# A change to a kernel

A Trainium2 kernel in Tile for eight cores. Each change is traced through the code before it is run; then its result is given, and at the end why.

## The inputs

From the reference program:

~~~python
kernel_name = 'mk_macaron_d1_jaxref_r4_291074'
~~~

The reference program's inputs, by name, type and shape, before any split over the cores:

~~~text
L0_attn_hidden_states: bfloat16 [2, 1024, 512]
L0_attn_W_in: bfloat16 [512, 4640]
L0_attn_b_in: bfloat16 [4640]
L0_attn_conv_w: bfloat16 [2560, 4]
L0_attn_conv_b: bfloat16 [2560]
L0_attn_A_log: bfloat16 [32]
L0_attn_D_param: bfloat16 [32]
L0_attn_dt_bias: bfloat16 [32]
L0_attn_norm_w: bfloat16 [2048]
L0_attn_W_out: bfloat16 [2048, 512]
L0_attn_b_out: bfloat16 [512]
L0_attn_mup_vector: bfloat16 [4640]
L0_ffn_gate_w: bfloat16 [8, 512]
L0_ffn_expert_w: bfloat16 [8, 512, 512]
L0_ffn_expert_b: bfloat16 [8, 512]
~~~

## The kernel

This version passes the check below.

~~~python
from concourse import bass, mybir
from concourse.libnrt import (
    PhysicalAddress,
    get_dma_mask_from_physical,
    logical_to_physical_core_id,
)
BF = mybir.dt.bfloat16
F32 = mybir.dt.float32
ACT = mybir.ActivationFunctionType
OP = mybir.AluOpType
EPS = 1e-5
E, D, H = 8, 512, 32
NZ, NX, NCH = 16, 20, 36
def input_shard_spec():
    return {"L0_attn_hidden_states": ("core_a", ("core_b", "hbm"), None)}
def _peer(arm, rank):
    logical = arm.logical - arm.logical % 8 + rank
    phys = logical_to_physical_core_id(logical, arm.node_id_4, trn_type="TRN2")
    return PhysicalAddress.from_phys(phys), get_dma_mask_from_physical(arm.pa.phys, phys)
def _mask_from(arm, rank):
    logical = arm.logical - arm.logical % 8 + rank
    phys = logical_to_physical_core_id(logical, arm.node_id_4, trn_type="TRN2")
    return get_dma_mask_from_physical(phys, arm.pa.phys)
def _bits(m):
    return bin(m).count("1")
def kernel(tc, ins, outs):
    with (
        tc.sbuf_pool(name="const", bufs=1) as cp,
        tc.sbuf_pool(name="big", bufs=1) as bp,
        tc.sbuf_pool(name="work", bufs=2) as wp,
        tc.psum_pool(name="ps", bufs=4) as pp,
    ):
        with tc.manual_schedule(engines={mybir.EngineType.PE}):
            _body(tc, ins, outs, cp, bp, wp, pp)
def _body(tc, ins, outs, cp, bp, wp, pp):
    nc = tc.nc
    out = outs[0]
    v, s, g, t = nc.vector, nc.scalar, nc.gpsimd, nc.tensor
    pid = nc.vector.partition_id()
    count = [0]
    def psum(shape, dt=F32, tag=None):
        if tag is None:
            tag = "my"[count[0] % 2]
            count[0] += 1
        return pp.tile(shape, dt, name="ps_" + tag, tag="ps_" + tag)
    q = nc.sync
    xin = cp.tile([128, 2, D], BF, name="xin")
    for c in range(2):
        q.dma_start(out=xin[:, c], in_=ins["L0_attn_hidden_states"][0, c * 128 : (c + 1) * 128])
    gw8 = cp.tile([8, D], BF, name="gw8")
    q.dma_start(out=gw8[:], in_=ins["L0_ffn_gate_w"][:, :])
    we = bp.tile([128, E, 4, D], BF, name="we")
    def load_expert(e):
        q.dma_start(out=we[:, e], in_=ins["L0_ffn_expert_w"][e].rearrange("(k p) o -> p k o", p=128))
    load_expert(0)
    load_expert(1)
    eb = cp.tile([8, D], BF, name="eb")
    q.dma_start(out=eb[:], in_=ins["L0_ffn_expert_b"][:, :])
    load_expert(2)
    load_expert(3)
    rows = cp.tile([128, 128], BF, name="rows")
    v.memset(rows[:], 0.0)
    ROW_B, ROW_M, ROW_CB, ROW_N = 0, 36, 72, 92
    q.dma_start(out=rows[0:36], in_=ins["L0_attn_b_in"][0:4608].rearrange("(r c) -> r c", c=128))
    q.dma_start(out=rows[36:72], in_=ins["L0_attn_mup_vector"][0:4608].rearrange("(r c) -> r c", c=128))
    q.dma_start(out=rows[72:92], in_=ins["L0_attn_conv_b"][:].rearrange("(r c) -> r c", c=128))
    q.dma_start(out=rows[92:108], in_=ins["L0_attn_norm_w"][:].rearrange("(r c) -> r c", c=128))
    cwr = cp.tile([NX, 128, 4], BF, name="cwr")
    q.dma_start(out=cwr[:], in_=ins["L0_attn_conv_w"][:, :].rearrange("(r c) k -> r c k", c=128))
    load_expert(4)
    load_expert(5)
    hb = cp.tile([128, 5, H], BF, name="hb")
    for i, src in enumerate(
        (
            ins["L0_attn_b_in"][4608:4640],
            ins["L0_attn_mup_vector"][4608:4640],
            ins["L0_attn_dt_bias"][:],
            ins["L0_attn_A_log"][:],
            ins["L0_attn_D_param"][:],
        )
    ):
        q.dma_start(out=hb[:, i], in_=src.partition_broadcast(128))
    load_expert(6)
    load_expert(7)
    w_in = ins["L0_attn_W_in"]
    wx = bp.tile([128, 4, 2592], BF, name="wx")
    for c0, c1 in ((2048, 2592), (0, 512), (512, 1024), (1024, 1536), (1536, 2048)):
        q.dma_start(out=wx[:, :, c0:c1], in_=w_in[:, 2048 + c0 : 2048 + c1].rearrange("(k p) c -> p k c", p=128))
    s.preload_act_table_set("natural_log_exp_and_others")
    gat = bp.tile([128, 7, 2, D], BF, name="gat")
    halo_in = cp.tile([3, D], BF, name="halo_in")
    st_in = bp.tile([128, 3, 512], BF, name="st_in")
    dec_in = cp.tile([128, 2, 8], F32, name="dec_in")
    ident = cp.tile([128, 128], BF, name="ident")
    g.memset(ident[:], 0.0)
    g.affine_select(ident[:], ident[:], [[-1, 128]], OP.not_equal, 1.0, base=0, channel_multiplier=1)
    onesb = cp.tile([128, 128], BF, name="onesb")
    g.memset(onesb[:], 1.0)
    epsc = cp.tile([128, 1], F32, name="epsc")
    g.memset(epsc[:], EPS)
    upper = cp.tile([128, 128], F32, name="upper")
    g.memset(upper[:], 1.0)
    g.affine_select(upper[:], upper[:], [[1, 128]], OP.is_ge, 0.0, base=0, channel_multiplier=-1)
    ones = cp.tile([128, 128], F32, name="ones")
    g.memset(ones[:], 1.0)
    causal = cp.tile([128, 128], BF, name="causal")
    g.memset(causal[:], 0.0)
    g.affine_select(causal[:], causal[:], [[1, 128]], OP.is_ge, -30000.0, base=0, channel_multiplier=-1)
    tri = cp.tile([128, 32], BF, name="tri")
    place = cp.tile([128, 224], BF, name="place")
    g.memset(place[:], 0.0)
    for i in range(4):
        P = slice(i * 32, i * 32 + 32)
        g.tensor_copy(tri[P], causal[P, P])
        g.tensor_copy(place[P, 96:128], ident[P, P])
    mean_w = cp.tile([128, 128], BF, name="mean_w")
    g.memset(mean_w[:], 1.0 / 256)
    sel = cp.tile([128, 4, 32], BF, name="sel")
    g.memset(sel[:], 1.0)
    g.affine_select(sel[:], sel[:], [[-32, 4], [0, 32]], OP.is_ge, 0.0, base=-28, channel_multiplier=1)
    g.affine_select(sel[:], sel[:], [[32, 4], [0, 32]], OP.is_ge, 0.0, base=31, channel_multiplier=-1)
    flags = cp.tile([128, 8, 4], F32, name="flags")
    g.memset(flags[:], 0.0)
    fv = flags[:].rearrange("p (b k) d -> p b k d", b=2)
    g.memset(fv[:, :, 1:, 0], 1.0)
    for d in range(1, 4):
        g.memset(fv[:, :, : 4 - d, d], 1.0)
    pre = bp.tile([128, 2, 560], BF, name="pre")
    g.memset(pre[:], 1.0)
    rpre = pre[:, :, 0:256].rearrange("p c (g s) -> p c g s", s=32)
    lpre = pre[:, :, 256:512].rearrange("p c (g s) -> p c g s", s=32)
    g.memset(lpre[:, :, :, 27:32], 0.0)
    g.memset(rpre[:, :, :, 24:27], -30000.0)
    g.memset(rpre[:, :, :, 27:28], 0.0)
    for r in range(1, 4):
        for pre_, sign in ((lpre, 1), (rpre, -1)):
            ap = pre_[:, :, :, 23 + r]
            g.affine_select(
                ap, ap, [[0, 2], [0, 8]], OP.is_ge, 0.0, base=-32 * r if sign > 0 else 32 * r - 1, channel_multiplier=sign
            )
    g.memset(gat[:], 0.0)
    cc_cm = tc.collective(
        replica_groups=[list(range(8))], shared_outs=[halo_in[:], st_in[:], gat[:], dec_in[:]], sems=7
    )
    cc = cc_cm.__enter__()
    idle = bp.tile([128, 512], BF, name="idle", tag="cfar")
    v.memset(idle[:], 0.0)
    pins = {"six": [], "silu": [], "late": []}
    stage = ["six"]
    def act6(*a, **k):
        i = s.activation(*a, **k)
        pins[stage[0]].append(i.ins)
        return i
    NOSYNC = mybir.DependencyInfo(mybir.DependencyClass.NoSync, mybir.DependencyReason.DATA)
    def table(name, earlier):
        load = s.preload_act_table_set(name)
        for i in earlier:
            tc.add_manual_dep(load.ins, i.name, NOSYNC, reason="table set")
        return load.ins
    def behind(load, ins_list):
        for i in ins_list:
            tc.add_manual_dep(i, load.name, NOSYNC, reason="table set")
    SYNC = mybir.DependencyInfo(mybir.DependencyClass.Sync, mybir.DependencyReason.DATA)
    normed, aggr, rstd, early, copied = [], [], [], [], []
    def layernorm(src, dst):
        with tc.high_priority():
            return _layernorm(src, dst)
    def centred(src, dst):
        with tc.high_priority():
            return _layernorm(src, dst, False)
    def _layernorm(src, dst, scaled=True):
        st = wp.tile([128, 6], F32, name="ln_st")
        i = v.bn_stats(st[:], src)
        if aggr:
            tc.add_manual_dep(i.ins, aggr[-1].ins.name, NOSYNC, reason="chunks in turn")
        mv = wp.tile([128, 2], F32, name="ln_mv")
        aggr.append(v.bn_aggr(mv[:], st[:]))
        if len(copied) == 1:
            tc.add_manual_dep(aggr[-1].ins, copied[0].ins.name, NOSYNC, reason="chunks in turn")
        if not scaled:
            aggr.append(v.tensor_scalar(dst, src, mv[:, 0:1], None, OP.subtract))
        ls = wp.tile([128, 1], F32, name="ln_ls")
        i = act6(ls[:], mv[:, 1:2], ACT.Ln, bias=epsc[:])
        for j in rstd[-1:] + (early if rstd else early[:1]):
            tc.add_manual_dep(i.ins, j.ins.name, NOSYNC, reason="chunks in turn")
        if rstd:
            early.clear()
        rs = wp.tile([128, 1], F32, name="ln_rs")
        rstd.append(act6(rs[:], ls[:], ACT.Exp, scale=-0.5))
        if scaled:
            normed.append(v.tensor_scalar(dst, src, mv[:, 0:1], rs[:], OP.subtract, OP.mult))
        return mv, rs
    def transpose4(dst, src, on_act=False):
        ps = psum([128, 4, 128], BF)
        for k in range(4):
            t.transpose(ps[:, k], src[:, k * 128 : (k + 1) * 128], ident[:])
        if on_act:
            early.append(act6(dst, ps[:], ACT.Copy))
        else:
            copied.append(v.tensor_copy(dst, ps[:]))
    def warm(n):
        for _ in range(n):
            ps = psum([128, 512])
            t.matmul(ps[:], idle[:, :128], idle[:], start=True, stop=True)
    class Moe:
        def __init__(self, c, src, first):
            self.c, self.src, self.first = c, src, first
            self.acc_in = src
            self.gx, self.gbc = gx[:, c], gbc[:, c]
            self.lt = None
        def raw(self):
            self.lt = wp.tile([128, 4, 128], BF, name="moe_lt", tag="bw")
            transpose4(self.lt[:], self.src, on_act=True)
        def inputs(self):
            xh = wp.tile([128, D], BF, name="moe_xh")
            self.mv, self.rs = centred(self.src, xh[:])
            self.hrs = wp.tile([128, 1], F32, name="moe_hrs")
            v.tensor_scalar(self.hrs[:], self.rs[:], 0.5, None, OP.mult)
            self.xh = xh
        def turn(self):
            self.xt = wp.tile([128, 4, 128], BF, name="moe_xt")
            with tc.high_priority():
                transpose4(self.xt[:], self.xh[:])
        def gates(self):
            with tc.high_priority():
                self._gates()
        def _gates(self):
            lt = self.lt or self.xt
            lg = psum([128, 8])
            for k in range(4):
                t.matmul(lg[:], lt[:, k], gwt[:, k], start=k == 0, stop=k == 3)
            if self.first:
                ls = wp.tile([128, 8], F32, name="moe_ls")
                nm = wp.tile([128, 1], F32, name="moe_nm")
                v.tensor_scalar(nm[:], self.mv[:, 0:1], -1.0, None, OP.mult)
                v.scalar_tensor_tensor(ls[:], sgw[:], nm[:], lg[:], OP.mult, OP.add)
            else:
                ls = lg
            top = wp.tile([128, 8], F32, name="moe_top")
            v.max(top[:], ls[:])
            neg = wp.tile([128, 1], F32, name="moe_neg")
            v.tensor_scalar(neg[:], top[:, 0:1], self.rs[:], -1.0, OP.mult, OP.mult)
            ex = wp.tile([128, 8], F32, name="moe_ex")
            act6(ex[:], ls[:], ACT.Exp, bias=neg[:], scale=self.rs[:])
            gt = wp.tile([128, 8], F32, name="moe_gt")
            sm = wp.tile([128, 1], F32, name="moe_sm")
            v.scalar_tensor_tensor(gt[:], ls[:], top[:, 1:2], ex[:], OP.is_ge, OP.mult, accum_out=sm[:])
            rc = wp.tile([128, 1], F32, name="moe_rc")
            v.reciprocal(rc[:], sm[:])
            self.gb = wp.tile([128, 2, 8], BF, name="moe_gb")
            v.tensor_scalar(self.gb[:, 1], gt[:], rc[:], self.hrs[:], OP.mult, OP.mult)
            self.last = v.tensor_scalar(self.gb[:, 0], gt[:], rc[:], 0.5, OP.mult, OP.mult)
            if self.first or self.c == 0:
                self.gt = wp.tile([128, 8], F32, name="moe_gf")
                v.tensor_scalar(self.gt[:], gt[:], rc[:], self.hrs[:], OP.mult, OP.mult)
        def rows(self):
            gp = psum([16, 128], BF)
            t.transpose(gp[:], self.gb[:].rearrange("p a e -> p (a e)"), ident[:])
            self.gtt = wp.tile([16, 128], BF, name="moe_gtt")
            act6(self.gtt[:], gp[:], ACT.Copy)
        def spread(self, es, pool=()):
            n = len(es)
            ps = psum([128, n, 128])
            for j, e in enumerate(es):
                t.matmul(ps[:, j], ident[:16, 8 + e : 9 + e].to_broadcast([16, 128]), self.gtt[:], start=True, stop=True)
            act6(self.gbc[:, es[0] : es[0] + n], ps[:], ACT.Copy)
            for e in es:
                (g if e in pool else v).tensor_tensor(
                    self.gx[:, e], self.xt[:], self.gbc[:, e].unsqueeze(1).to_broadcast([128, 4, 128]), OP.mult
                )
        def gated(self, es, cols=slice(0, D), dst=None, between=None):
            n = cols.stop - cols.start
            ps = psum([128, n])
            t.matmul(ps[:], self.gtt[:8], eb[:, cols], start=True, stop=False)
            for e in es:
                for k in range(4):
                    t.matmul(
                        ps[:], self.gx[:, e, k], we[:, e, k, cols], start=False, stop=e == es[-1] and k == 3,
                    )
                if between and e in between:
                    between[e]()
            v.tensor_tensor(xa[self.c][:, cols] if dst is None else dst, ps[:], self.acc_in[:, cols], OP.add)
        def expert(self, e, hold=False, mid=None):
            ps = psum([128, D])
            for k in range(4):
                t.matmul(ps[:], self.xt[:, k], we[:, e, k], start=k == 0, stop=k == 3)
                if mid and k == 1:
                    mid()
            def evacuate():
                self.evac = v.scalar_tensor_tensor(
                    xa[self.c][:], ps[:], self.gt[:, e : e + 1], self.acc_in, OP.mult, OP.add
                )
                self.acc_in = xa[self.c][:]
            if hold:
                return evacuate
            evacuate()
    xa = [bp.tile([128, D], F32, name="xa%d" % c) for c in range(2)]
    gx = bp.tile([128, 2, E, 4, 128], BF, name="gx", tag="ee")
    gbc = bp.tile([128, 2, E, 128], BF, name="gbc", tag="cdec")
    m1 = [Moe(c, xin[:, c], True) for c in range(2)]
    warm(4)
    gwt = cp.tile([128, 4, 8], BF, name="gwt")
    sgw = cp.tile([128, 8], F32, name="sgw")
    with tc.high_priority():
        m1[0].raw()
        m1[1].raw()
        ps = psum([128, 4, 8], BF)
        for k in range(4):
            t.transpose(ps[:, k], gw8[:, k * 128 : (k + 1) * 128], ident[:8, :8])
        early.append(act6(gwt[:], ps[:], ACT.Copy))
    m1[0].inputs()
    m1[0].turn()
    warm(1)
    with tc.high_priority():
        ps = psum([128, 8])
        for k in range(4):
            t.matmul(ps[:], onesb[:], gwt[:, k], start=k == 0, stop=k == 3)
        early.append(act6(sgw[:], ps[:], ACT.Copy))
    m1[0].gates()
    m1[1].inputs()
    m1[0].expert(0, mid=m1[1].turn)
    m1[1].gates()
    m1[1].expert(0)
    m1[0].expert(1)
    m1[1].expert(1)
    anchor = m1[1].evac.ins.name
    for m in m1:
        m.expert(2)
    m1[1].rows()
    m1[0].rows()
    m1[0].expert(3)
    m1[1].spread(range(4, 8))
    m1[1].expert(3)
    m1[0].spread(range(4, 8))
    def late(i):
        tc.add_manual_dep(i.ins, anchor, NOSYNC, reason="parameters wait")
    m1[1].gated(range(4, 8))
    ps = psum([128, 128], BF)
    t.transpose(ps[:], rows[:], ident[:])
    pv = cp.tile([128, 128], F32, name="pv")
    v.tensor_copy(pv[:], ps[:])
    cwk = cp.tile([NX, 4, 128], BF, name="cwk")
    late(v.tensor_copy(cwk[:], cwr[:].rearrange("r c k -> r k c")))
    ps = psum([128, 4, NX], BF)
    for k in range(4):
        t.transpose(ps[:, k], cwk[:, k], ident[:NX, :NX])
    cw = cp.tile([128, NX, 4], BF, name="cw")
    v.tensor_tensor(
        cw[:],
        ps[:].rearrange("p k r -> p r k"),
        pv[:, ROW_M + NZ : ROW_M + NCH].unsqueeze(2).to_broadcast([128, NX, 4]),
        OP.mult,
    )
    i32 = place[:, 96:128]
    dgb = bp.tile([128, 4, 4, 128], BF, name="dgb")
    for i in range(4):
        g.tensor_tensor(
            dgb[:, i],
            ident[:].unsqueeze(1).to_broadcast([128, 4, 128]),
            cw[:, 16 + i].unsqueeze(2).to_broadcast([128, 4, 128]),
            OP.mult,
        )
    dgx = bp.tile([128, 16, 4, 32], BF, name="dgx")
    for i in range(0, 16, 4):
        g.tensor_tensor(
            dgx[:, i : i + 4].rearrange("p a k c -> p (a k) c"),
            i32.unsqueeze(1).to_broadcast([128, 16, 32]),
            cw[:, i : i + 4].rearrange("p a k -> p (a k)").unsqueeze(2).to_broadcast([128, 16, 32]),
            OP.mult,
        )
    cws = cp.tile([128, NX], F32, name="cws")
    v.tensor_reduce(cws[:], cw[:], mybir.AxisListType.X, OP.add)
    cb = cp.tile([128, NX], F32, name="cb")
    v.tensor_tensor(cb[:], cws[:], pv[:, ROW_B + NZ : ROW_B + NCH], OP.mult)
    v.tensor_tensor(cb[:], cb[:], pv[:, ROW_CB : ROW_CB + NX], OP.add)
    cbx = cp.tile([128, 4, 4], F32, name="cbx")
    for a in range(4):
        for r in range(4):
            g.tensor_copy(
                cbx[a * 32 : a * 32 + 32, :, r].rearrange("p (f u) -> p f u", u=2),
                cb[r * 32 : r * 32 + 32, 0:16].rearrange("p (f a u) -> p f a u", f=2, u=2)[:, :, a],
            )
    zb = cp.tile([128, NZ], F32, name="zb")
    v.tensor_tensor(zb[:], pv[:, ROW_B : ROW_B + NZ], pv[:, ROW_M : ROW_M + NZ], OP.mult)
    vf = cp.tile([128, 4], F32, name="vf")
    late(v.tensor_copy(vf[:], flags[:, bass.ds(pid, 1), :].rearrange("p a d -> p (a d)")))
    vs = vf[:, 1:4]
    vm1 = cp.tile([128, 1], F32, name="vm1")
    v.tensor_scalar(vm1[:], vf[:, 0:1], -1.0, None, OP.add)
    hb0 = cp.tile([128, NX], F32, name="hb0")
    v.tensor_scalar(hb0[:, 0:4], pv[:, ROW_B + NZ + 16 : ROW_B + NCH], vm1[:], None, OP.mult)
    v.tensor_scalar(hb0[:, 4:20], pv[:, ROW_B + NZ : ROW_B + NZ + 16], vm1[:], None, OP.mult)
    bsum = cp.tile([128, 4], F32, name="bsum")
    late(v.tensor_reduce(bsum[:], ident[:].rearrange("p (b q) -> p q b", q=4), mybir.AxisListType.X, OP.add))
    bhi = cp.tile([128, 1], F32, name="bhi")
    late(
        v.tensor_reduce(
            bhi[:], ident[:].rearrange("p (b s) -> p b s", s=32)[:, :, 24:28], mybir.AxisListType.XY, OP.add
        )
    )
    v.tensor_scalar(bsum[:], bsum[:], bhi[:], None, OP.max)
    bmask = bp.tile([128, 4, 128], BF, name="bmask", tag="stAb")
    late(v.tensor_copy(bmask[:], bsum[:].unsqueeze(2).to_broadcast([128, 4, 128])))
    dtb = cp.tile([128, H], F32, name="dtb")
    late(v.tensor_tensor(dtb[:], hb[:, 0], hb[:, 1], OP.mult))
    v.tensor_tensor(dtb[:], dtb[:], hb[:, 2], OP.add)
    nega = cp.tile([128, H], F32, name="nega")
    act6(nega[:], hb[:, 3], ACT.Exp)
    v.tensor_scalar(nega[:], nega[:], -1.0, None, OP.mult)
    xt = bp.tile([128, 4, 262], BF, name="xt")
    XS = (slice(0, 128), slice(131, 259))
    xhs = []
    def norm_chunk(c):
        xh = wp.tile([128, D], BF, name="m_xh", tag="moe_xh")
        layernorm(xa[c][:], xh[:])
        xhs.append(xh)
    def hsmall(name):
        return bp.tile([128, 2, H], F32, name=name)
    lw, dt, dA, lnd, wexp = map(hsmall, ("lw", "dt", "dA", "lnd", "wexp"))
    u, au, ew = map(hsmall, ("u", "au", "ew"))
    cv = bp.tile([128, 2, 2, H], F32, name="cv")
    rem = bp.tile([128, 2, 2, H], F32, name="rem")
    rowsT = bp.tile([128, 2, 2, 2, 128], BF, name="rowsT")
    lT = rowsT[:, :, 0]
    rT = bp.tile([128, 2, 2, 4, 128], BF, name="rT", tag="rT")
    cdec = bp.tile([128, 2, 2, 4, 128], BF, name="cdec", tag="cdec")
    dec = bp.tile([128, 2, 8], F32, name="dec")
    ee = bp.tile([128, 2, 2, 4, 4, 128], BF, name="ee", tag="ee")
    def dt_of(c):
        with tc.high_priority():
            _dt_of(c)
    def _dt_of(c):
        dtp = psum([128, H])
        for k in range(4):
            t.matmul(dtp[:], xt[:, k, XS[c]], wx[:, k, 2560:2592], start=k == 0, stop=k == 3)
        v.tensor_tensor(u[:, c], dtp[:], hb[:, 1], OP.mult)
        v.tensor_tensor(u[:, c], u[:, c], dtb[:], OP.add)
        v.scalar_tensor_tensor(au[:, c], u[:, c], -1.0, u[:, c], OP.mult, OP.max)
        act6(au[:, c], au[:, c], ACT.Exp, scale=-1.0)
        v.tensor_scalar(ew[:, c], au[:, c], 1.0, None, OP.add)
        act6(lw[:, c], ew[:, c], ACT.Ln)
        v.scalar_tensor_tensor(au[:, c], ew[:, c], -1.0, au[:, c], OP.add, OP.subtract)
        v.tensor_tensor(lw[:, c], lw[:, c], au[:, c], OP.subtract)
        v.scalar_tensor_tensor(dt[:, c], u[:, c], 0.0, lw[:, c], OP.max, OP.add)
        v.tensor_tensor(dA[:, c], dt[:, c], nega[:], OP.mult)
        v.tensor_scalar(dA[:, c], dA[:, c], -88.0, None, OP.max)
        v.tensor_scalar(lnd[:, c], dt[:, c], 6e-20, None, OP.max)
        act6(lnd[:, c], lnd[:, c], ACT.Ln)
    def gq(ap):
        return ap.rearrange("p (g q) -> p g q", q=4)
    def cumsum(c):
        with tc.high_priority():
            _cumsum(c)
    def _cumsum(c):
        csp = psum([128, 2, H], tag="m")
        t.matmul(csp[:, 0], upper[:], dA[:, c], start=True, stop=True)
        t.matmul(csp[:, 1], ones[:], dA[:, c], start=True, stop=True)
        v.tensor_copy(cv[:, c, 0], csp[:, 0])
        v.tensor_tensor(cv[:, c, 1], lnd[:, c], csp[:, 0], OP.subtract)
        def part(i):
            return pre[:, c, i * 4 : i * 4 + 536].rearrange("p (w x) -> p w x", w=2)[:, :, 0:256].rearrange(
                "p w (g s) -> p w g s", s=32
            )[:, :, :, 0:4]
        full, left = (x[:, c].rearrange("p w (g q) -> p w g q", q=4) for x in (cv, rem))
        v.tensor_copy(part(0), full)
        v.tensor_tensor(left, full, part(0), OP.subtract)
        v.tensor_copy(part(1), left)
        v.tensor_tensor(left, left, part(1), OP.subtract)
        v.tensor_copy(part(2), left)
        act6(rpre[:, c, :, 28:32], gq(cv[:, c, 0]), ACT.Exp)
        v.tensor_tensor(wexp[:, c], cv[:, c, 1], csp[:, 1], OP.add)
        act6(wexp[:, c], wexp[:, c], ACT.Exp)
    turned = {}
    def turn_rows(c):
        with tc.high_priority():
            _turn_rows(c)
    def _turn_rows(c):
        ps = psum([128, 2, 2, 128], BF, tag="m")
        for hf in range(2):
            t.transpose(ps[:, 0, hf], lpre[:, c, hf * 4 : hf * 4 + 4].rearrange("p a b -> p (a b)"), ident[:])
            t.transpose(ps[:, 1, hf], rpre[:, c, hf * 4 : hf * 4 + 4].rearrange("p a b -> p (a b)"), ident[:])
        v.tensor_copy(rowsT[:, c], ps[:])
        for hf in range(2):
            turned[c] = v.tensor_tensor(
                rT[:, c, hf],
                rowsT[:, c, 1, hf].unsqueeze(1).to_broadcast([128, 4, 128]),
                bmask[:],
                OP.mult,
            )
    def scores(c, hf, tag="y"):
        dps = []
        for q4 in range(4):
            P = slice(q4 * 32, q4 * 32 + 32)
            dps.append(psum([128, 4, 128], tag=tag))
            t.matmul(dps[q4][:], lT[P, c, hf], rT[P, c, hf], start=True, stop=False, skip_group_check=True)
        for b in range(4):
            for q4 in range(4):
                P = slice(q4 * 32, q4 * 32 + 32)
                t.matmul(
                    dps[q4][:, :, b * 32 : b * 32 + 32], place[P, 96 - b * 32 : 224 - b * 32],
                    tri[P].unsqueeze(1).to_broadcast([32, 4, 32]),
                    start=False, stop=b == 3, skip_group_check=True,
                )
        for q4 in range(4):
            act6(ee[:, c, hf, q4], dps[q4][:], ACT.Exp)
    xb = bp.tile([128, NX, 259], BF, name="xb")
    order = [16, 17, 18, 19] + list(range(16))
    def wx_tile(i, k):
        return wx[:, k, order[i] * 128 : order[i] * 128 + 128]
    def proj_b(i, mid=None):
        ps = psum([128, 4, 128], tag="m")
        for j in range(4):
            for k in range(4):
                t.matmul(ps[:, j], wx_tile(i + j, k), xt[:, k, XS[1]], start=k == 0, stop=k == 3)
            if mid and j == 1:
                mid()
        act6(xb[:, i : i + 4, 131:259], ps[:], ACT.Copy)
    def proj_a(i, tag="m"):
        n = min(3, NX - i)
        ps = psum([128, 3, 131], tag=tag)
        for j in range(n):
            for k in range(4):
                t.matmul(ps[:, j], wx_tile(i + j, k), xt[:, k, 0:131], start=k == 0, stop=k == 3)
        if i < 6:
            act6(xb[:, i : i + n, 3:131], ps[:, :n, 0:128], ACT.Copy)
        else:
            v.tensor_copy(xb[:, i : i + n, 3:131], ps[:, :n, 0:128])
        v.scalar_tensor_tensor(
            xb[:, i : i + n, 0:3], ps[:, :n, 128:131], vf[:, 0:1],
            hb0[:, i : i + n].unsqueeze(2).to_broadcast([128, n, 3]), OP.mult, OP.add,
        )
    norm_chunk(1)
    wz = bp.tile([128, 4, 2048], BF, name="wz")
    for c0 in range(0, 2048, 512):
        i = q.dma_start(out=wz[:, :, c0 : c0 + 512], in_=w_in[:, c0 : c0 + 512].rearrange("(k p) c -> p k c", p=128))
        tc.add_manual_dep(i.ins, normed[-1].ins.name, SYNC, reason="the halo leaves first")
    wo = bp.tile([128, 16, D], BF, name="wo")
    wo_src = ins["L0_attn_W_out"][:, :].rearrange("(t p) o -> p t o", p=128)
    for i in range(0, 16, 8):
        q.dma_start(out=wo[:, i : i + 8], in_=wo_src[:, i : i + 8])
    bo = cp.tile([128, D], BF, name="bo")
    q.dma_start(out=bo[:], in_=ins["L0_attn_b_out"][:].partition_broadcast(128))
    for arm in tc.SwitchCoreId([mybir.EngineType.Pool], n=128):
        me = arm.logical % 8
        pa, mask = _peer(arm, me // 4 * 4 + (me + 1) % 4)
        cc.remote_dma(
            halo_in[:], xhs[0][125:128], remote_sem=cc.sems[0], pid=pa.pnc, routing_id=pa.rid, dma_engine_mask=mask
        )
        cc.wait_inc(
            cc.sems[0], _bits(_mask_from(arm, me // 4 * 4 + (me + 3) % 4)), acquire=[halo_in[:]], expected_ns=2500
        )
    dd = bp.tile([128, 2, 4, 32], BF, name="dd")
    for a in range(4):
        P = slice(a * 32, a * 32 + 32)
        for f in range(2):
            g.tensor_tensor(
                dd[P, f],
                i32[P].unsqueeze(1).to_broadcast([32, 4, 32]),
                hb[P, 4, f * 16 + a * 4 : f * 16 + a * 4 + 4].unsqueeze(2).to_broadcast([32, 4, 32]),
                OP.mult,
            )
    m1[0].gated(range(4, 8), between={6: lambda: transpose4(xt[:, :, XS[1]], xhs[0][:])})
    norm_chunk(0)
    dt_of(1)
    proj_b(0)
    proj_b(4)
    proj_b(8)
    transpose4(xt[:, :, XS[0]], xhs[1][:])
    proj_b(12, lambda: cumsum(1))
    hp = psum([128, 4, 4], BF, tag="m")
    for k in range(4):
        t.transpose(hp[:, k, 0:3], halo_in[:, k * 128 : (k + 1) * 128], ident[:3, :3])
    with tc.high_priority():
        v.tensor_copy(xt[:, :, 128:131], hp[:, :, 0:3])
    dt_of(0)
    proj_b(16)
    turn_rows(1)
    proj_a(0)
    proj_a(3)
    scores(1, 0)
    cumsum(0)
    proj_a(6)
    scores(1, 1)
    turn_rows(0)
    proj_a(9)
    proj_a(12)
    scores(0, 0)
    scores(0, 1, "m")
    proj_a(15, "y")
    proj_a(18, "y")
    to_silu = table("silu_and_others", pins["six"])
    stage[0] = "silu"
    ssd = bp.tile([128, 4 * 2592], BF, name="ssd", tag="wx")
    xtok = ssd[:, 0:4096].rearrange("p (c n) -> p c n", c=2)
    zs = ssd[:, 4096:8192].rearrange("p (c t i) -> p c t i", c=2, t=NZ)
    btok = ssd[:, 8192:8704].rearrange("p (c n) -> p c n", c=2)
    xs = bp.tile([128, NX, 256], BF, name="xs")
    def conv_bc(i):
        ps = psum([128, 2, 256])
        for j in range(2):
            for k in range(4):
                t.matmul(ps[:, j], dgb[:, i + j, k], xb[:, i + j, k : k + 256], start=k == 0, stop=k == 3)
        for j in range(2):
            act6(xs[:, 16 + i + j], ps[:, j], ACT.Silu, bias=cb[:, 16 + i + j : 17 + i + j])
    GR = [slice(i * 32, i * 32 + 32) for i in range(4)]
    def conv_quad(f, u, tag):
        ps = [psum([128, 256], tag=tag) for _ in range(4)]
        for k in range(4):
            for a in range(4):
                for r in range(4):
                    i = f * 8 + 2 * a + u
                    t.matmul(
                        ps[r][GR[a]], dgx[GR[r], i, k], xb[GR[r], 4 + i, k : k + 256],
                        start=k == 0, stop=k == 3, skip_group_check=True,
                    )
        for r in range(4):
            act6(xs[:, f * 8 + u * 4 + r], ps[r][:], ACT.Silu, bias=cbx[:, f * 2 + u, r : r + 1])
    def z_pair(i, tag=None):
        ps = psum([128, 2, 256], tag=tag)
        for j in range(2):
            for k in range(4):
                t.matmul(
                    ps[:, j].rearrange("p (c n) -> p c n", c=2), wz[:, k, (i + j) * 128 : (i + j + 1) * 128],
                    xt[:, k].rearrange("p (c n) -> p c n", c=2)[:, :, 0:128], start=k == 0, stop=k == 3,
                )
        for j in range(2):
            act6(
                zs[:, :, i + j], ps[:, j].rearrange("p (c n) -> p c n", c=2), ACT.Silu,
                scale=pv[:, ROW_M + i + j : ROW_M + i + j + 1], bias=zb[:, i + j : i + j + 1],
            )
    def tok_major(c, tiles, dst):
        ps = psum([128, len(tiles), 128], BF)
        for j, i in enumerate(tiles):
            t.transpose(ps[:, j], xs[:, i, c * 128 : c * 128 + 128], ident[:])
        v.tensor_copy(*(dst(ps) if callable(dst) else (dst, ps[:].rearrange("p a b -> p (a b)"))))
    gs = bp.tile([128, 4, 2, 2, 128], BF, name="gs", tag="dgb")
    def cross():
        gps = [psum([128, 2, 2, 128]) for _ in range(4)]
        for c in range(2):
            for hf in range(2):
                for q4 in range(4):
                    P = slice(q4 * 32, q4 * 32 + 32)
                    sl = slice(c * 128, c * 128 + 128)
                    t.matmul(gps[q4][:, c, hf], xs[P, 16 + hf, sl], xs[P, 18 + hf, sl], start=True, stop=True)
        for q4 in range(4):
            v.tensor_copy(gs[:, q4], gps[q4][:])
    def mix(c):
        return [
            v.tensor_tensor(
                ee[:, c, hf, q4], ee[:, c, hf, q4],
                gs[:, q4, c, hf].unsqueeze(1).to_broadcast([128, 4, 128]), OP.mult,
            )
            for hf in range(2)
            for q4 in range(4)
        ]
    def decays(c):
        for hf in range(2):
            cps = psum([128, 4, 128])
            t.matmul(cps[:], sel[:].rearrange("p a b -> p (a b)"), rT[:, c, hf], start=True, stop=True)
            v.tensor_copy(dec[:, c, hf * 4 : hf * 4 + 4], cps[:, :, 127])
            v.tensor_tensor(
                cdec[:, c, hf], xs[:, 18 + hf, c * 128 : c * 128 + 128].unsqueeze(1).to_broadcast([128, 4, 128]),
                cps[:], OP.mult,
            )
    def xtok_quad(f, u):
        for c in range(2):
            def views(ps):
                o = xtok[:, c, f * 1024 : f * 1024 + 1024].rearrange("p (a x) -> p a x", a=4)
                return (
                    o[:, :, u * 128 : u * 128 + 128].rearrange("p a (r i) -> p r a i", r=4),
                    ps[:].rearrange("p r (a i) -> p r a i", a=4),
                )
            tok_major(c, range(f * 8 + u * 4, f * 8 + u * 4 + 4), views)
    conv_bc(0)
    conv_bc(2)
    z_pair(0)
    conv_quad(0, 0, "m")
    conv_quad(0, 1, "y")
    for c in range(2):
        tok_major(c, (16, 17), btok[:, c])
    decays(1)
    xtok_quad(0, 0)
    conv_quad(1, 0, "m")
    decays(0)
    dsend = bp.tile([128, 8], F32, name="dsend")
    v.tensor_tensor(dsend[:], dec[:, 0], dec[:, 1], OP.mult)
    for arm in tc.SwitchCoreId([mybir.EngineType.Pool], n=128):
        me = arm.logical % 8
        total = 0
        for d in range(1, 3):
            pa, mask = _peer(arm, me // 4 * 4 + (me + 4 - d) % 4)
            cc.remote_dma(
                dec_in[:, d - 1], dsend[:], remote_sem=cc.sems[5], pid=pa.pnc, routing_id=pa.rid, dma_engine_mask=mask
            )
            total += _bits(_mask_from(arm, me // 4 * 4 + (me + d) % 4))
        cc.wait_inc(cc.sems[5], total, acquire=[dec_in[:]], expected_ns=2500)
    wst = bp.tile([128, 3, 8], F32, name="wst")
    v.tensor_scalar(wst[:, 1], dec_in[:, 0], vs[:, 1:2], None, OP.mult)
    v.tensor_scalar(wst[:, 2], dec_in[:, 0], vs[:, 2:3], None, OP.mult)
    v.tensor_tensor(wst[:, 2], wst[:, 2], dec_in[:, 1], OP.mult)
    xtok_quad(0, 1)
    conv_quad(1, 1, "y")
    cross()
    xtok_quad(1, 0)
    z_pair(2)
    xtok_quad(1, 1)
    z_pair(4, "y")
    def xh_tok(c, h):
        return xtok[:, c, h * 64 : h * 64 + 64]
    stAb = bp.tile([128, 8, 64], BF, name="stAb", tag="stAb")
    stsend = bp.tile([128, 3, 512], BF, name="stsend")
    sacc = bp.tile([128, 8, 64], F32, name="sacc")
    def b64(ap):
        return ap.unsqueeze(2).to_broadcast([128, 8, 64])
    bws = []
    for c in range(2):
        bw = wp.tile([128, 8, 4, 32], BF, name="bw")
        weighed = g.tensor_tensor(
            bw[:],
            btok[:, c].rearrange("p (g s) -> p g s", s=32).unsqueeze(2).to_broadcast([128, 8, 4, 32]),
            gq(wexp[:, c]).unsqueeze(3).to_broadcast([128, 8, 4, 32]),
            OP.mult,
        )
        bws.append(bw)
    def state(c):
        ps = psum([128, 8, 64])
        for h in range(H):
            hf, q4, q_ = h // 16, h // 4 % 4, h % 4
            t.matmul(
                ps[q4 * 32 : q4 * 32 + 32, hf * 4 + q_], bws[c][:, h // 4, q_], xh_tok(c, h),
                start=h // 4 < 4 and q_ == 0, stop=True, skip_group_check=True,
            )
        return ps
    sp = [state(0), state(1)]
    with tc.high_priority():
        v.tensor_tensor(sacc[:], sp[0][:], b64(dec[:, 1]), OP.mult)
        v.tensor_tensor(sacc[:], sacc[:], sp[1][:], OP.add)
        act6(stsend[:, 0].rearrange("p (a b) -> p a b", a=8), sacc[:], ACT.Copy, scale=vs[:, 0:1])
        sent = v.tensor_tensor(stsend[:, 1].rearrange("p (a b) -> p a b", a=8), sacc[:], b64(wst[:, 1]), OP.mult)
        g.tensor_tensor(stsend[:, 2].rearrange("p (a b) -> p a b", a=8), sacc[:], b64(wst[:, 2]), OP.mult)
        act6(stAb[:], sp[0][:], ACT.Copy)
    for arm in tc.SwitchCoreId([mybir.EngineType.Pool], n=128):
        me = arm.logical % 8
        total = 0
        for d in range(1, 4):
            pa, mask = _peer(arm, me // 4 * 4 + (me + d) % 4)
            cc.remote_dma(
                st_in[:, d - 1], stsend[:, d - 1], remote_sem=cc.sems[1],
                pid=pa.pnc, routing_id=pa.rid, dma_engine_mask=mask,
            )
            total += _bits(_mask_from(arm, me // 4 * 4 + (me + 4 - d) % 4))
        cc.wait_inc(cc.sems[1], total, acquire=[st_in[:]], expected_ns=3500)
    for i in mix(0):
        tc.add_manual_dep(i.ins, sent.ins.name, NOSYNC, reason="the states leave first")
    cfar = bp.tile([128, 2, 4, 128], BF, name="cfar", tag="cfar")
    far = g.tensor_tensor(
        cfar[:].rearrange("p f q i -> p (f q) i"), cdec[:, 1].rearrange("p f q i -> p (f q) i"),
        dec[:, 0].unsqueeze(2).to_broadcast([128, 8, 128]), OP.mult,
    )
    tc.add_manual_dep(far.ins, weighed.ins.name, NOSYNC, reason="the states first")
    for i in range(6, NZ - 2, 2):
        z_pair(i, "y" if i == 6 else "m")
    def y_out(ys, h):
        hf, q4, q_ = h // 16, h // 4 % 4, h % 4
        return ys[q4][(q_ % 2) * 64 : (q_ % 2) * 64 + 64, hf * 2 + q_ // 2]
    def direct(c, ys):
        sl = slice(c * 128, (c + 1) * 128)
        for hf in range(2):
            for u in range(2):
                for r in range(4):
                    for q4 in range(4):
                        t.matmul(
                            ys[q4][GR[r], hf * 2 + u], dd[GR[q4], hf, 2 * u + r // 2],
                            xs[GR[q4], hf * 8 + u * 4 + r, sl],
                            start=hf == 0 and u == 0, stop=False, skip_group_check=True,
                        )
    def intra(c, ys):
        for q4 in range(4):
            for hf in range(2):
                for q_ in range(4):
                    h = hf * 16 + q4 * 4 + q_
                    t.matmul(
                        y_out(ys, h), xh_tok(c, h), ee[:, c, hf, q4, q_], start=False, stop=False,
                        skip_group_check=True,
                    )
    hsum = bp.tile([128, 2, 512], BF, name="hsum", tag="rT")
    hin = hsum[:, 1].rearrange("p (h n) -> p h n", h=8)
    def inter(c, ys):
        terms = [(hin, cfar if c else cdec[:, 0])]
        if c:
            terms.insert(0, (stAb, cdec[:, 1]))
        for state_, dec_ in terms:
            for hf in range(2):
                for q_ in range(4):
                    for q4 in range(4):
                        P = slice(q4 * 32, q4 * 32 + 32)
                        t.matmul(
                            y_out(ys, hf * 16 + q4 * 4 + q_), state_[P, hf * 4 + q_], dec_[P, hf, q_],
                            start=False, stop=True, skip_group_check=True,
                        )
    yb = bp.tile([128, 2, NZ, 128], BF, name="yb", tag="xb")
    yn = bp.tile([128, 2, NZ, 128], BF, name="yn", tag="dgx")
    def pick(ap, q4):
        return ap.rearrange("p (f r) i -> p f r i", f=2)[:, :, q4 * 2 : q4 * 2 + 2]
    made = {}
    def in_turn(*keys):
        for a, b in zip(keys, keys[1:]):
            tc.add_manual_dep(made[b], made[a].name, NOSYNC, reason="pieces in turn")
    def gate(c, ys, q4):
        made["gate", c, q4] = v.tensor_tensor(
            pick(yb[:, c], q4), ys[q4][:].rearrange("p (f r) i -> p f r i", f=2), pick(zs[:, c], q4), OP.mult
        ).ins
    sqs = {}
    def square(c, q4):
        sqs[c, q4] = sq = wp.tile([128, 2, 2, 128], BF, name="sq", tag="moe_xt")
        if q4 == 0 or q4 == 3 - c:
            made["sq", c, q4] = act6(sq[:], pick(yb[:, c], q4), ACT.Square).ins
        else:
            made["sq", c, q4] = (g if c else v).tensor_tensor(
                sq[:], pick(yb[:, c], q4), pick(yb[:, c], q4), OP.mult
            ).ins
    def rms(c, q4):
        sq = sqs[c, q4]
        ps = psum([128, 2, 128], tag="y")
        for r in range(2):
            t.matmul(ps[:], mean_w[:], sq[:, :, r], start=r == 0, stop=r == 1)
        made["ln", c, q4] = act6(ps[:], ps[:], ACT.Ln, bias=epsc[:]).ins
        rb = wp.tile([128, 2, 128], BF, name="rms_r", tag="moe_xh")
        made["exp", c, q4] = act6(rb[:], ps[:], ACT.Exp, scale=-0.5).ins
        made["yn", c, q4] = v.tensor_tensor(
            pick(yn[:, c], q4), pick(yb[:, c], q4), rb[:].unsqueeze(2).to_broadcast([128, 2, 2, 128]), OP.mult
        ).ins
    def out_proj(c, ps, q4):
        for i in (q4 * 2, q4 * 2 + 1, 8 + q4 * 2, 9 + q4 * 2):
            t.matmul(ps[:], yn[:, c, i], wo[:, i], start=i == 0, stop=i == 15)
        if q4 == 3:
            v.tensor_tensor(xa[c][:], ps[:], xa[c][:], OP.add)
    ysA = [psum([128, 4, 128], tag="y") for _ in range(4)]
    direct(0, ysA)
    z_pair(NZ - 2, "m")
    to_exp = table("natural_log_exp_and_others", pins["silu"])
    stage[0] = "late"
    for c in range(2):
        g.tensor_tensor(xa[c][:], xa[c][:], bo[:], OP.add)
    intra(0, ysA)
    with tc.high_priority():
        v.tensor_tensor(hsum[:, 0], st_in[:, 0], st_in[:, 1], OP.add)
        v.tensor_tensor(hsum[:, 1], hsum[:, 0], st_in[:, 2], OP.add)
    for i in mix(1):
        tc.add_manual_dep(i.ins, sent.ins.name, NOSYNC, reason="the states leave first")
    for i in range(16):
        if i < 10:
            x = v.tensor_scalar(wo[:, i], wo[:, i], pv[:, ROW_N + i : ROW_N + i + 1], None, OP.mult)
            tc.add_manual_dep(x.ins, turned[0].ins.name, NOSYNC, reason="the decays first")
        else:
            g.tensor_scalar(wo[:, i], wo[:, i], pv[:, ROW_N + i : ROW_N + i + 1], None, OP.mult)
    ysB = [psum([128, 4, 128], tag="m") for _ in range(4)]
    direct(1, ysB)
    inter(0, ysA)
    with tc.high_priority():
        gate(0, ysA, 0)
        square(0, 0)
        gate(0, ysA, 1)
        square(0, 1)
        gate(0, ysA, 2)
        square(0, 2)
    intra(1, ysB)
    with tc.high_priority():
        rms(0, 0)
        gate(0, ysA, 3)
        square(0, 3)
    inter(1, ysB)
    with tc.high_priority():
        rms(0, 1)
    rms(0, 2)
    po = [psum([128, D], tag="y"), None]
    out_proj(0, po[0], 0)
    gate(1, ysB, 0)
    square(1, 0)
    gate(1, ysB, 1)
    square(1, 1)
    out_proj(0, po[0], 1)
    rms(0, 3)
    gate(1, ysB, 2)
    square(1, 2)
    rms(1, 0)
    out_proj(0, po[0], 2)
    gate(1, ysB, 3)
    square(1, 3)
    rms(1, 1)
    out_proj(0, po[0], 3)
    rms(1, 2)
    po[1] = psum([128, D], tag="m")
    out_proj(1, po[1], 0)
    rms(1, 3)
    out_proj(1, po[1], 1)
    in_turn(("gate", 0, 0), ("gate", 0, 1), ("sq", 0, 1), ("gate", 0, 2), ("sq", 0, 2), ("yn", 0, 0), ("gate", 0, 3),
            ("yn", 0, 1), ("gate", 1, 0), ("yn", 0, 2), ("gate", 1, 1), ("yn", 0, 3), ("gate", 1, 2), ("yn", 1, 0),
            ("gate", 1, 3))
    in_turn(("sq", 0, 0), ("ln", 0, 0), ("exp", 0, 0), ("ln", 0, 1), ("exp", 0, 1), ("ln", 0, 2), ("exp", 0, 2),
            ("sq", 0, 3), ("sq", 1, 0), ("ln", 0, 3), ("exp", 0, 3), ("ln", 1, 0), ("exp", 1, 0))
    gx = bp.tile([128, 2, E, 4, 128], BF, name="gx2", tag="ee")
    gbc = bp.tile([128, 2, E, 128], BF, name="gbc2", tag="cdec")
    m2 = [Moe(c, xa[c][:], False) for c in range(2)]
    m2[0].inputs()
    out_proj(1, po[1], 2)
    m2[0].turn()
    out_proj(1, po[1], 3)
    m2[0].gates()
    m2[1].inputs()
    for e in range(2):
        m2[0].expert(e)
    held = [m2[0].expert(2, True)]
    m2[1].turn()
    m2[0].rows()
    held.append(m2[0].expert(3, True))
    m2[1].gates()
    with tc.high_priority():
        m2[0].spread(range(5, 8), pool=(6, 7))
    held.append(m2[0].expert(4, True))
    for evacuate in held:
        evacuate()
        tc.add_manual_dep(m2[0].evac.ins, m2[1].last.ins.name, NOSYNC, reason="gates first")
    ob = bp.tile([128, 2, D], BF, name="ob", tag="xt")
    of = out[:, :, :].rearrange("b s d -> (b s) d").rearrange("(r c p) d -> p r c d", c=2, p=128)
    def gather(c, cols, sem):
        for arm in tc.SwitchCoreId([mybir.EngineType.Pool], n=128):
            me = arm.logical % 8
            if me:
                pa, mask = _peer(arm, 0)
                cc.remote_dma(
                    gat[:, me - 1, c, cols], ob[:, c, cols], remote_sem=sem,
                    pid=pa.pnc, routing_id=pa.rid, dma_engine_mask=mask,
                )
            else:
                cc.wait_inc(
                    sem, sum(_bits(_mask_from(arm, r)) for r in range(1, 8)), acquire=[gat[:, :, c, cols]],
                    expected_ns=2500,
                )
    def store(c, cols):
        nc.sync.dma_start(out=of[:, 0, c, cols], in_=ob[:, c, cols])
        nc.sync.dma_start(out=of[:, 1:8, c, cols], in_=gat[:, :, c, cols])
    m2[0].gated(
        range(5, 8), dst=ob[:, 0],
        between={5: m2[1].rows, 6: lambda: m2[1].spread(range(4)), 7: lambda: m2[1].spread(range(4, 8))},
    )
    gather(0, slice(0, D), cc.sems[2])
    store(0, slice(0, D))
    for sem, cols, ready in (
        (3, slice(0, 256), slice(0, 256)), (4, slice(256, 384), None), (6, slice(384, 512), slice(256, 512)),
    ):
        m2[1].gated(range(8), cols, ob[:, 1, cols])
        gather(1, cols, cc.sems[sem])
        if ready:
            store(1, ready)
    behind(to_silu, pins["silu"])
    behind(to_exp, pins["late"])
    cc_cm.__exit__(None, None, None)
~~~

## The check

Each version is built for the chip and then run in the instruction-level simulator with its race detector on. The run must end, and the outputs must be finite and agree with the reference within bounds. A version can fail by a data race, a semaphore race, a deadlock, NaN or inf, wrong values, a read of memory that it has not written, or a refusal by the build. The simulator fills memory that was never written with NaN and refuses most reads of bytes that still belong to an earlier tile. Tile gives a tile its slot at its first write; tiles of one tag take their slots in the order in which the code first writes them, while other ready work may be reordered; a deadlock over slots is found when the kernel is built.

## Change 1, to the kernel above

~~~diff
--- before.py
+++ after.py
@@ -37,8 +37,9 @@
     out = outs[0]
     v, s, g, t = nc.vector, nc.scalar, nc.gpsimd, nc.tensor
     pid = nc.vector.partition_id()
-    count = [0]
+    count, only = [0], [None]
     def psum(shape, dt=F32, tag=None):
+        tag = tag or only[0]
         if tag is None:
             tag = "my"[count[0] % 2]
             count[0] += 1
@@ -603,7 +604,7 @@
         for j in range(2):
             act6(xs[:, 16 + i + j], ps[:, j], ACT.Silu, bias=cb[:, 16 + i + j : 17 + i + j])
     GR = [slice(i * 32, i * 32 + 32) for i in range(4)]
-    def conv_quad(f, u, tag):
+    def conv_quad(f, u, tag, raw=False):
         ps = [psum([128, 256], tag=tag) for _ in range(4)]
         for k in range(4):
             for a in range(4):
@@ -613,8 +614,15 @@
                         ps[r][GR[a]], dgx[GR[r], i, k], xb[GR[r], 4 + i, k : k + 256],
                         start=k == 0, stop=k == 3, skip_group_check=True,
                     )
+        out_, bias = xs[:, f * 8 + u * 4 : f * 8 + u * 4 + 4], cbx[:, f * 2 + u]
         for r in range(4):
-            act6(xs[:, f * 8 + u * 4 + r], ps[r][:], ACT.Silu, bias=cbx[:, f * 2 + u, r : r + 1])
+            if raw:
+                with tc.high_priority():
+                    v.tensor_scalar(out_[:, r], ps[r][:], bias[:, r : r + 1], None, OP.add)
+            else:
+                act6(out_[:, r], ps[r][:], ACT.Silu, bias=bias[:, r : r + 1])
+        if raw:
+            act6(out_, out_, ACT.Silu)
     def z_pair(i, tag=None):
         ps = psum([128, 2, 256], tag=tag)
         for j in range(2):
@@ -671,16 +679,17 @@
                     ps[:].rearrange("p r (a i) -> p r a i", a=4),
                 )
             tok_major(c, range(f * 8 + u * 4, f * 8 + u * 4 + 4), views)
+    only[0] = "y"
+    conv_quad(0, 0, "y", raw=True)
+    conv_quad(0, 1, "m", raw=True)
     conv_bc(0)
     conv_bc(2)
-    z_pair(0)
-    conv_quad(0, 0, "m")
-    conv_quad(0, 1, "y")
+    xtok_quad(0, 0)
+    conv_quad(1, 0, "m")
     for c in range(2):
         tok_major(c, (16, 17), btok[:, c])
     decays(1)
-    xtok_quad(0, 0)
-    conv_quad(1, 0, "m")
+    xtok_quad(0, 1)
     decays(0)
     dsend = bp.tile([128, 8], F32, name="dsend")
     v.tensor_tensor(dsend[:], dec[:, 0], dec[:, 1], OP.mult)
@@ -698,13 +707,11 @@
     v.tensor_scalar(wst[:, 1], dec_in[:, 0], vs[:, 1:2], None, OP.mult)
     v.tensor_scalar(wst[:, 2], dec_in[:, 0], vs[:, 2:3], None, OP.mult)
     v.tensor_tensor(wst[:, 2], wst[:, 2], dec_in[:, 1], OP.mult)
-    xtok_quad(0, 1)
-    conv_quad(1, 1, "y")
-    cross()
+    conv_quad(1, 1, "m")
     xtok_quad(1, 0)
-    z_pair(2)
+    z_pair(0)
     xtok_quad(1, 1)
-    z_pair(4, "y")
+    only[0] = None
     def xh_tok(c, h):
         return xtok[:, c, h * 64 : h * 64 + 64]
     stAb = bp.tile([128, 8, 64], BF, name="stAb", tag="stAb")
@@ -758,8 +765,9 @@
         dec[:, 0].unsqueeze(2).to_broadcast([128, 8, 128]), OP.mult,
     )
     tc.add_manual_dep(far.ins, weighed.ins.name, NOSYNC, reason="the states first")
-    for i in range(6, NZ - 2, 2):
-        z_pair(i, "y" if i == 6 else "m")
+    cross()
+    for i in range(2, NZ - 2, 2):
+        z_pair(i, "y" if i <= 6 else "m")
     def y_out(ys, h):
         hf, q4, q_ = h // 16, h // 4 % 4, h % 4
         return ys[q4][(q_ % 2) * 64 : (q_ % 2) * 64 + 64, hf * 2 + q_ // 2]
@@ -853,7 +861,9 @@
             x = v.tensor_scalar(wo[:, i], wo[:, i], pv[:, ROW_N + i : ROW_N + i + 1], None, OP.mult)
             tc.add_manual_dep(x.ins, turned[0].ins.name, NOSYNC, reason="the decays first")
         else:
-            g.tensor_scalar(wo[:, i], wo[:, i], pv[:, ROW_N + i : ROW_N + i + 1], None, OP.mult)
+            x = g.tensor_scalar(wo[:, i], wo[:, i], pv[:, ROW_N + i : ROW_N + i + 1], None, OP.mult)
+            if i > 12:
+                tc.add_manual_dep(x.ins, far.ins.name, NOSYNC, reason="the states first")
     ysB = [psum([128, 4, 128], tag="m") for _ in range(4)]
     direct(1, ysB)
     inter(0, ysA)
~~~

### Trace

Step 1. The hunks, in order.
- `psum`: a new cell `only`. `tag = tag or only[0]` lets it replace the alternation between `ps_m` and `ps_y` (four one-bank slots each).
- `conv_quad`: a `raw` form. VectorE adds the bias from PSUM into `xs`, then one wide ACT Silu runs in place on four tiles of `xs`.
- Order of phases: `only[0] = "y"`, quads (0,0) and (0,1) raw and first, then `conv_bc`, `xtok_quad(0,0)`, quad (1,0), `btok`, `decays(1)`, `xtok_quad(0,1)`, `decays(0)`.
- Next stretch: `cross()`, `z_pair(2)` and `z_pair(4, "y")` leave. `z_pair(0)` arrives, and `only[0] = None` closes the stretch.
- After `far`: `cross()` is added, and the z loop starts at 2. Buffers: `gs` (tag `dgb`), `zs`.
- `wo` scaling: the GpSimd tiles with i above 12 get a NoSync edge behind `far`.

Step 2. Does the tag helper exceed the eight banks? `name="ps_" + tag` still only yields `ps_m` or `ps_y`. With `only[0]` at "y", `count` does not move, and an explicit "m" still wins because `tag or only[0]` keeps it. Each tile is at most 2 KiB per partition: `[128, 2, 256]` F32 is 2048 bytes, `[128, 256]` F32 is 1024. The pool remains 2 tags times 4 slots.

Step 3. Can the new PSUM order lock up? TensorE is under `manual_schedule`, so it follows the code. Quad (0,0) takes four y slots, which earlier `scores(0, 0)` and the `proj_a` calls on "y" free through their ACT and VectorE reads. Quad (0,1) takes four m slots. `conv_bc(0)` and `conv_bc(2)` take one y each, waiting on the raw adds of quad (0,0), which depend on finished matmuls and on `cbx`, written earlier in the code. The later tiles (`tok_major`, `decays`, `z_pair(0)`) are each filled and then evacuated before another four are needed. No tile in this stretch is held across a later request, so no slot cycle shows here.

Step 4. Is the raw operation legal and ordered? `v.tensor_scalar(out_[:, r], ps[r][:], bias[:, r : r + 1], None, OP.add)` has one PSUM tensor, an SBUF pointer scalar, and a bf16 SBUF output. The Trainium skill's PSUM page limits VectorE to one PSUM tensor input and excludes pointer scalars from that count. `out_` is `[128, 4, 256]`, since u=0 and f=0 give `xs[:, 0:4]` and f=1, u=1 gives `xs[:, 12:16]`. The bias is `cbx[:, f * 2 + u]`, shape `[128, 4]`, the same four values as before. `act6(out_, out_, ACT.Silu)` reads what the four adds wrote, and Tile tracks that RAW. The intermediate rounding to bf16 is small.

Step 5. Do the moved readers find their `xs` tiles? `xtok_quad(0,0)` reads tiles 0 to 3, and `xtok_quad(0,1)` reads 4 to 7, both from the raw quads already issued. `btok` reads 16 and 17 from `conv_bc(0)`. `decays` reads 18 and 19 from `conv_bc(2)`. `xtok_quad(1,0)` reads 8 to 11 from quad (1,0), and `xtok_quad(1,1)` reads 12 to 15 from quad (1,1), issued just before. All writers precede their readers.

Step 6. Are all z tiles written? `z_pair(0)` gives 0 and 1. `range(2, NZ - 2, 2)` with NZ=16 gives 2, 4, ..., 12, so tiles 2 to 13. `z_pair(NZ - 2, "m")` gives 14 and 15. The first `gate` comes after all of them, so `zs` is complete.

Step 7. Who writes `gs` before it is read? The writer is in `cross`: `v.tensor_copy(gs[:, q4], gps[q4][:])`, and no other line writes it. The readers are in `mix(c)`: `ee[:, c, hf, q4]` is multiplied by `gs[:, q4, c, hf].unsqueeze(1).to_broadcast([128, 4, 128])`. In the old order `cross()` sat after `conv_quad(1, 1, "y")`, well before `mix(0)`.

Step 8. The new order, line by line: `sp = [state(0), state(1)]`, the state sends, then `for i in mix(0): tc.add_manual_dep(...)`, then `cfar` and `far`, then `tc.add_manual_dep(far.ins, weighed.ins.name, ...)`, and only then the added `cross()`. The `mix(0)` loop is not part of any hunk and stands above `cfar`, so it is traced before `cross()`. Its eight trips, hf 0 to 1 and q4 0 to 3, all read `gs[:, q4, 0, hf]` while `gs` has had no write at all.

Step 9. Could reordering rescue it? Dependencies come from the access history in trace order. For these reads no earlier write of `gs` exists, so no RAW edge can form. The later copies in `cross` become writes after reads, ordered behind `mix(0)` rather than before it. The manual edge in the loop points only to `sent`. The fault therefore holds on every schedule.

Step 10. What do the bytes hold? `gs` has tag `dgb` with `bufs=1` and takes its slot at its first write, which is now in `cross`. At `mix(0)` the slot is still that of the earlier tile `dgb`, the diagonal weights read by `conv_bc`. A read through `gs` is then of a tile with no data, in bytes that belong to another tile. If it were let through, `ee[:, 0]` would be multiplied by the wrong values. `mix(1)` comes after `cross()` and is not affected.

Step 11. The remaining hunk: `x = g.tensor_scalar(wo[:, i], ...)` for i of 13, 14 and 15 behind `far`. `far` is issued earlier on the same engine and depends on `weighed`, `cdec` and `dec`, none of which needs `wo`. No cycle.

Step 12. Weighing. The tags, raw quads, `xs` order, z coverage and `wo` edges all close. The certain fault is `mix(0)` reading `gs` before `cross()` writes it. The form to expect is a refused read of unwritten or foreign bytes. Less likely, the builder stops earlier on a tile that is read without a slot, as a refusal or a deadlock. The forecast is a failure by a read of memory not yet written.

Verdict before the run: it reads memory that it has not written, or goes out of bounds (chance of passing: 3 in 100).

### Result

The version read memory that it had not written, or went out of bounds.

~~~text
concourse.bass_interp.WorkerFailure: Worker process crashed during simulation: 3 (exit code 1), 4 (exit code 1)
Worker 3 raised RuntimeError: Attempt to read data for sbuf tensor gs_1236 (id: 125) accessed memory that's potentially conflicting with
- dgb_448 (line 356, id: 78)
(The other workers' errors are in this exception's `raised`, and on stderr.)
~~~

## Trying a fix

Steps 7 to 10 found this fault: the message's `gs_1236` (id 125) is `gs`, read by `mix(0)` before `cross()` writes it, and `dgb_448` (id 78, line 356) is the earlier tile in its slot. Calling `cross()` just above `mix(0)`, after the state sends, keeps the intended delay.

~~~diff
--- before.py
+++ after.py
@@ -758,4 +758,5 @@
             total += _bits(_mask_from(arm, me // 4 * 4 + (me + 4 - d) % 4))
         cc.wait_inc(cc.sems[1], total, acquire=[st_in[:]], expected_ns=3500)
+    cross()
     for i in mix(0):
         tc.add_manual_dep(i.ins, sent.ins.name, NOSYNC, reason="the states leave first")
@@ -766,5 +767,4 @@
     )
     tc.add_manual_dep(far.ins, weighed.ins.name, NOSYNC, reason="the states first")
-    cross()
     for i in range(2, NZ - 2, 2):
         z_pair(i, "y" if i <= 6 else "m")
~~~

The copies into `gs` now precede both `mix` calls in trace order, so each read gets its edge and `gs` takes the slot after `conv_bc` has read `dgb`. TensorE's order is unchanged, because the moved span requests no PSUM tile, and `cross` still takes two slots of each tag. The remaining risk is a second fault hidden behind the first, in the raw quads or the slot order; the count of alternating tags keeps its parity, so a pass is likely. Chance of passing: 88 in 100.

The patched version passed the check.

The run confirms that the patched version builds, simulates without a race and matches the reference; it was not run on a chip. The patch cures the fault: `mix(0)` now waits for the copies in `cross()`. It adds no further order and keeps TensorE's order. By the code, moving the `mix(0)` loop below `cross()` where change 1 put it would also serve (not run). The raw quads and the `wo` edges passed together with the rest, so neither is proven alone.

## Why change 1 failed

A read gets its edge from a write earlier in trace order; one traced with no earlier write gets none. The rule comes from the trace order and the check. Before the change, `cross()` after `conv_quad(1, 1, "y")` protected the eight multiplies. The refused reader must be in `mix(0)`, since `mix(1)` follows the copies. By the code, a chip would scale `ee[:, 0]` by stale bytes (not run).

The trace in hindsight. Steps 7 to 10 decided it and hold. The message bears out the foreign-bytes form of step 10 and settles the doubt in step 12 about an earlier stop in the build: simulation was reached.

Step 3 goes too far where it says "No tile in this stretch is held across a later request": each quad holds its first tile across three further `psum` requests before any evacuation. Four slots per tag suffice, so its conclusion of no slot cycle stands, and the patched version, which keeps that order, passed.

To carry over. When a change moves a call that fills a tile, list every reader of that tile and check that the call still precedes each in program order, especially where the tile reuses another's slot by tag.
